# A change to a kernel

A Trainium2 kernel in Tile for eight cores. Each change is traced through the code before it is run; then its result is given, and at the end why.

## The inputs

From the reference program:

~~~python
kernel_name = 'mk_seq_postln_d1_jaxref_r8_66d5f3'
~~~

The reference program's inputs, by name, type and shape, before any split over the cores:

~~~text
L0_attn_x: bfloat16 [2, 2048, 128]
L0_attn_ln_gamma: bfloat16 [128]
L0_attn_ln_beta: bfloat16 [128]
L0_attn_in_proj_w: bfloat16 [512, 128]
L0_attn_conv_w: bfloat16 [256, 1, 4]
L0_attn_conv_b: bfloat16 [256]
L0_attn_x_proj_w: bfloat16 [96, 256]
L0_attn_dt_proj_w: bfloat16 [256, 64]
L0_attn_dt_proj_b: bfloat16 [256]
L0_attn_A_log: bfloat16 [256, 16]
L0_attn_D: bfloat16 [256]
L0_attn_out_proj_w: bfloat16 [128, 256]
L0_ffn_Wg: bfloat16 [128, 8]
L0_ffn_bg: bfloat16 [8]
L0_ffn_W1: bfloat16 [8, 128, 512]
L0_ffn_b1: bfloat16 [8, 512]
L0_ffn_W2: bfloat16 [8, 512, 128]
L0_ffn_b2: bfloat16 [8, 128]
~~~

## The kernel

This version passes the check below.

~~~python
import numpy as np
import ml_dtypes
import concourse.bass as bass
import concourse.tile as tile
from concourse import mybir
F32 = mybir.dt.float32
BF = mybir.dt.bfloat16
HF = mybir.dt.float16
ACTF = mybir.ActivationFunctionType
ALU = mybir.AluOpType
ALL8 = [list(range(8))]
def input_shard_spec():
    return {"L0_attn_x": ("core_a", None, None)}
def _tables():
    un = np.zeros((128, 4, 2, 128))
    red = np.zeros((128, 4, 2, 128))
    for b in range(2):
        for c in range(4):
            for h in range(2):
                for a in range(16):
                    for nh in range(2):
                        src = b * 64 + c * 16 + a
                        dst = nh * 64 + b * 32 + h * 16 + a
                        un[src, c, h, dst] = 1
                        red[dst, c, h, src] = 1
    first = np.zeros((128, 512))
    first[:, 0:128] = np.eye(128)
    first[:, 128:256] = 2 * np.eye(128)
    first[:, 256:320] = np.vstack([np.eye(64), np.eye(64)])
    first[:, 384:512] = np.eye(128, k=-1)
    first[0, 384:511] -= 1
    bf = ml_dtypes.bfloat16
    return first.astype(bf), un.reshape(128, 1024).astype(bf), red.reshape(128, 1024).astype(bf)
def kernel(tc, ins, outs):
    nc = tc.nc
    I = {k.replace("L0_attn_", "").replace("L0_ffn_", "f_"): v for k, v in ins.items()}
    I = {k: v[tuple(slice(None) for _ in v.shape)] for k, v in I.items()}
    out = outs[0][:, :, :]
    first_np, un_np, red_np = _tables()
    t_first = nc.inline_tensor(first_np, name="t_first")
    t_un = nc.inline_tensor(un_np, name="t_un")
    t_red = nc.inline_tensor(red_np, name="t_red")
    t_mask = nc.inline_tensor(np.array([[0.0], [1.0], [1.0], [1.0]], np.float32), name="t_mask")
    pid = nc.sync.partition_id()
    c = pid % 4
    from contextlib import ExitStack
    with ExitStack() as st:
        W = st.enter_context(tc.tile_pool(name="w", bufs=1))
        S = st.enter_context(tc.tile_pool(name="s", bufs=1))
        R = st.enter_context(tc.tile_pool(name="r", bufs=2))
        D = st.enter_context(tc.tile_pool(name="dr", bufs=1, space=bass.MemoryType.DRAM))
        PA = st.enter_context(tc.tile_pool(name="pa", bufs=2, space=bass.MemoryType.PSUM))
        PB = st.enter_context(tc.tile_pool(name="pb", bufs=2, space=bass.MemoryType.PSUM))
        PC = st.enter_context(tc.tile_pool(name="pc", bufs=1, space=bass.MemoryType.PSUM))
        PD = st.enter_context(tc.tile_pool(name="pd", bufs=2, space=bass.MemoryType.PSUM))
        PE_ = st.enter_context(tc.tile_pool(name="pe", bufs=1, space=bass.MemoryType.PSUM))
        xt = S.tile([128, 4, 128], BF, name="xt")
        xh = S.tile([12, 128], BF, name="xh")
        tab = W.tile([128, 512], BF, name="tab")
        w1p = W.tile([128, 8, 512], HF, name="w1p")
        pre = W.tile([128, 2], F32, name="pre")
        eps6 = W.tile([128, 1], F32, name="eps6")
        identb, id2, redA, shift = tab[:, 0:128], tab[:, 128:256], tab[:, 256:384], tab[:, 384:512]
        win = W.tile([128, 2, 2, 128], BF, name="win")
        cw = W.tile([128, 2, 4], BF, name="cw")
        vec = W.tile([128, 8], BF, name="vec")
        xpw = W.tile([96, 256], BF, name="xpw")
        dtw = W.tile([128, 2, 64], BF, name="dtw")
        opw = W.tile([128, 256], BF, name="opw")
        alog = W.tile([128, 8], BF, name="alog")
        unw = W.tile([128, 8, 128], BF, name="unw")
        redw = W.tile([128, 8, 128], BF, name="redw")
        maskt = W.tile([128, 1], F32, name="maskt")
        w1 = W.tile([128, 8, 512], BF, name="w1")
        w2 = W.tile([128, 8, 4, 128], BF, name="w2")
        b2 = W.tile([128, 8, 128], BF, name="b2")
        wg = W.tile([128, 8], BF, name="wg")
        wgf = W.tile([128, 8], F32, name="wgf")
        warm = W.tile([128, 512], BF, name="warm")
        identh = W.tile([128, 128], HF, name="identh")
        identf = W.tile([128, 128], F32, name="identf")
        xperm = W.tile([96, 96], BF, name="xperm")
        vecf = W.tile([128, 8], F32, name="vecf")
        ones_b = W.tile([128, 128], BF, name="ones_b")
        nhalf = W.tile([128, 8], F32, name="nhalf")
        dg = W.tile([128, 8, 128], BF, name="dg")
        wz = W.tile([128, 2, 128], HF, name="wz")
        xpt = W.tile([128, 2, 96], BF, name="xpt")
        dtt = W.tile([64, 2, 128], BF, name="dtt")
        owt = W.tile([128, 2, 128], BF, name="owt")
        A = W.tile([128, 8], F32, name="A")
        st6 = S.tile([128, 5, 6], F32, name="st6")
        mv = S.tile([128, 5, 2], F32, name="mv")
        rstd = S.tile([128, 5], F32, name="rstd")
        hT = S.tile([128, 4, 131], HF, name="hT")
        uc = S.tile([128, 2, 4, 128], HF, name="uc")
        sz = S.tile([128, 2, 4, 128], BF, name="sz")
        xd = S.tile([96, 512], HF, name="xd")
        dd = S.tile([128, 4, 2, 2, 128], BF, name="dd")
        uD = S.tile([128, 2, 4, 128], BF, name="uD")
        NA = 3
        ab = [S.tile([128, 8, 514], F32, name=f"ab{i}") for i in range(NA)]
        dbb = [S.tile([128, 8, 514], BF, name=f"dbb{i}") for i in range(2)]
        hsb = [S.tile([128, 8, 514], BF, name=f"hsb{i}") for i in range(2)]
        bcb = [S.tile([128, 2, 8, 512], HF, name=f"bcb{i}") for i in range(2)]
        zt = ab[2][:, 0:2, 2:514]
        xn = bcb[1][:, 0, 0:2, :].rearrange("p j t -> p (j t)")[:, 0:640].rearrange("p (k t) -> p k t", k=5)
        wconv = bcb[1][:, 1, 0:2, :].rearrange("p h (k d) -> p h k d", k=4)
        rc = [S.tile([128, 2, 2, 128], BF, name=f"rc{k}") for k in range(4)]
        bcd = [D.tile([32, 8, 128], HF, name=f"bcd{k}") for k in range(4)]
        yr = [S.tile([128, 256], BF, name=f"yr{k}") for k in range(4)]
        ev = [D.tile([8, 128, 128], BF, name=f"ev{k}") for k in range(4)]
        x1e = S.tile([128, 4, 129], F32, name="x1e")
        x1 = x1e[:, :, 0:128]
        x1T = S.tile([128, 4, 128], HF, name="x1T")
        acc = S.tile([128, 4, 128], F32, name="acc")
        wgt = S.tile([128, 4, 8], F32, name="wgt")
        fo = S.tile([128, 4, 128], BF, name="fo")
        shared = [t[:] for t in rc + bcd + yr + ev]
        EN = mybir.EngineType
        with tc.collective(replica_groups=ALL8, shared_outs=shared, sems=16) as cc, tc.manual_schedule(
            engines={EN.Pool, EN.DVE, EN.Activation, EN.PE, EN.SP}
        ):
            sm = cc.sems
            x = I["x"]
            ap = bass.AP
            nc.scalar.dma_start(out=cw[:], in_=I["conv_w"].rearrange("(h p) o k -> p h (o k)", p=128))
            nc.scalar.dma_start(out=tab[:], in_=t_first[:, :])
            nc.scalar.dma_start(out=win[:].rearrange("p q h m -> p (q h) m"), in_=I["in_proj_w"].rearrange("(g p) m -> p g m", p=128))
            v0 = x[0, bass.ds(c * 128, 128), :]
            nc.sync.dma_start(
                out=xt[:], in_=ap(v0.tensor, v0.offset, [[128, 128], [512 * 128, 4], [1, 128]], runtime_checks=v0.runtime_checks)
            )
            vh = x[0, bass.ds(c * 128 + 509, 3), :]
            nc.sync.dma_start(
                out=xh[3:12, :], in_=ap(vh.tensor, vh.offset, [[512 * 128, 3], [128, 3], [1, 128]], runtime_checks=vh.runtime_checks)
            )
            nc.sync.dma_start(out=xh[0:3, :], in_=x[0, bass.ds((c * 128 + 2045) % 2048, 3), :])
            nc.scalar.dma_start(out=xpw[:], in_=I["x_proj_w"][:, :])
            nc.scalar.dma_start(out=dtw[:], in_=I["dt_proj_w"].rearrange("(h p) m -> p h m", p=128))
            for i, nm in enumerate(["ln_gamma", "ln_beta"]):
                nc.gpsimd.dma_start(out=vec[:, i : i + 1], in_=I[nm].unsqueeze(1))
            for i, nm in enumerate(["conv_b", "dt_proj_b", "D"]):
                nc.gpsimd.dma_start(out=vec[:, 2 + 2 * i : 4 + 2 * i], in_=I[nm].rearrange("(h p) -> p h", p=128))
            nc.sync.dma_start(out=maskt[:], in_=t_mask[bass.ds(c, 1), :].to_broadcast([128, 1]))
            w2v = I["f_W2"].rearrange("e (q h) d -> h e q d", h=128)
            nc.sync.dma_start(out=unw[:].rearrange("p a b -> p (a b)"), in_=t_un[:, :])
            nc.sync.dma_start(out=w1[:], in_=I["f_W1"].rearrange("e d h -> d e h"))
            nc.sync.dma_start(out=w2[:, 0:4], in_=w2v[:, 0:4])
            for nh in range(2):
                for b in range(2):
                    va = I["A_log"][bass.ds(pid * 16, 16), nh * 8 : nh * 8 + 8]
                    nc.sync.dma_start(
                        out=alog[nh * 64 + b * 32 : nh * 64 + b * 32 + 32, :],
                        in_=ap(va.tensor, va.offset, [[128 * 16, 2], [16, 16], [1, 8]], runtime_checks=va.runtime_checks),
                    )
            nc.scalar.dma_start(out=opw[:], in_=I["out_proj_w"][:, :])
            nc.vector.memset(warm[:], 0.0)
            scr = [PD.tile([128, 512], F32, name="pd")[:]]
            def keep(n):
                for _ in range(n):
                    nc.tensor.matmul(scr[0], warm[:, 0:128], warm[:, 0 : scr[0].shape[-1]], start=scr[0].shape[-1] == 512, stop=scr[0].shape[-1] == 512, skip_group_check=True)
            keep(10)
            nc.gpsimd.memset(nhalf[:], -0.5)
            nc.gpsimd.memset(eps6[:], 1e-6)
            nc.scalar.activation(pre[:, 0:1], warm[:, 0:1], ACTF.Sqrt)
            nc.gpsimd.tensor_copy(vecf[:], vec[:])
            for t in ab:
                nc.gpsimd.memset(t[:, :, 0:2], 0.0)
            for t in dbb:
                nc.gpsimd.memset(t[:, :, 0:2], 0.0)
            nc.gpsimd.memset(ones_b[:], 1.0)
            nc.gpsimd.memset(x1e[:, :, 128:129], 1.0)
            nc.gpsimd.memset(b2[:], 0.0)
            nc.gpsimd.dma_start(out=w1p[127:128], in_=I["f_b1"].unsqueeze(0))
            nc.gpsimd.dma_start(out=wgf[127:128], in_=I["f_bg"].unsqueeze(0))
            nc.vector.tensor_copy(identh[:], identb)
            nc.vector.tensor_copy(identf[:], identb)
            nc.vector.tensor_copy(xperm[:, 0:64], identb[0:96, 0:64])
            nc.vector.tensor_copy(
                xperm[:, 64:96].rearrange("p (n q j) -> p n q j", n=2, q=2),
                identb[0:96, 64:96].rearrange("p (q n j) -> p n q j", n=2, q=2),
            )
            nc.vector.memset(mv[:, 4, :], 1.0)
            nc.vector.tensor_tensor(
                out=dg[:],
                in0=identb.unsqueeze(1).to_broadcast([128, 8, 128]),
                in1=cw[:].rearrange("p h k -> p (h k)").unsqueeze(2).to_broadcast([128, 8, 128]),
                op=ALU.mult,
            )
            for h in range(2):
                ps = PA.tile([128, 4, 128], F32, name="ps")
                nc.tensor.matmul(ps[:], win[:, 0, h, :], dg[:, 4 * h : 4 * h + 4, :], start=True, stop=True)
                if h == 0:
                    nc.scalar.copy(wconv[:, h], ps[:])
            pw_ = PC.tile([128, 4, 128], F32, name="py")
            for h in range(2):
                nc.tensor.matmul(pw_[:, h, :], win[:, 1, h, :], identb, start=True, stop=True)
            for k in range(4):
                nc.vector.bn_stats(st6[:, k, :], xt[:, k, :])
            nc.vector.bn_stats(st6[0:12, 4, :], xh[:])
            for k in range(4):
                nc.vector.bn_aggr(mv[:, k, :], st6[:, k, :])
            nc.vector.bn_aggr(mv[0:12, 4, :], st6[0:12, 4, :])
            nc.scalar.activation(rstd[:], mv[:, :, 1], ACTF.Sqrt, bias=eps6[:, 0:1])
            nc.scalar.copy(wconv[:, 1], ps[:])
            nc.vector.tensor_copy(wz[:], pw_[:, 0:2, :])
            nc.vector.reciprocal(rstd[:], rstd[:])
            pe1 = PE_.tile([128, 4, 128], F32, name="pe")
            for h in range(2):
                nc.tensor.matmul(pe1[:, h, 0:96], xpw[:, h * 128 : h * 128 + 128], xperm[0:96, 0:96], start=True, stop=True)
                nc.tensor.matmul(pe1[0:64, 2 + h, :], dtw[:, h, :], identb, start=True, stop=True)
            for h in range(2):
                nc.tensor.matmul(pw_[:, 2 + h, :], opw[:, h * 128 : h * 128 + 128], identb, start=True, stop=True)
            nc.scalar.copy(xpt[:], pe1[:, 0:2, 0:96])
            nc.scalar.copy(dtt[:], pe1[0:64, 2:4, :])
            nc.scalar.activation(pre[:, 1:2], warm[:, 0:1], ACTF.Silu)
            keep(4)
            for k in range(4):
                nc.vector.tensor_scalar(xn[:, k, :], xt[:, k, :], mv[:, k, 0:1], rstd[:, k : k + 1], ALU.subtract, ALU.mult)
            nc.vector.tensor_scalar(xn[0:12, 4, :], xh[:], mv[0:12, 4, 0:1], rstd[0:12, 4:5], ALU.subtract, ALU.mult)
            nc.vector.tensor_scalar_mul(owt[:], pw_[:, 2:4, :], 0.5)
            ps = PD.tile([128, 4, 128], F32, name="pd")
            for k in range(4):
                nc.tensor.matmul(ps[:, k, :], xn[:, k, :], identh[:], start=True, stop=True)
            ps2 = PE_.tile([128, 512], F32, name="pe")
            nc.tensor.matmul(ps2[:, 0:12], xn[0:12, 4, :], identh[0:12, 0:12], start=True, stop=True)
            keep(4)
            nc.vector.tensor_scalar(hT[:, 0:2, 3:131], ps[:, 0:2], vecf[:, 0:1], vecf[:, 1:2], ALU.mult, ALU.add)
            nc.scalar.activation(hT[:, 2:4, 3:131], ps[:, 2:4], ACTF.Identity, bias=vecf[:, 1:2], scale=vecf[:, 0:1])
            nc.vector.tensor_scalar(
                hT[:, :, 0:3], ps2[:, 0:12].rearrange("p (k t) -> p k t", k=4), vecf[:, 0:1], vecf[:, 1:2], ALU.mult, ALU.add
            )
            nc.vector.tensor_scalar_mul(hT[:, 0, 0:3], hT[:, 0, 0:3], maskt[:, 0:1])
            pz = [PC.tile([128, 512], F32, name="py"), PE_.tile([128, 512], F32, name="pe")]
            px = PD.tile([128, 512], F32, name="pd")
            n0 = n1 = 0
            def send_bc(k):
                return cc.remote_dma_broadcast_einops(
                    bcd[k][:], xd[64:96, k * 128 : k * 128 + 128], remote_sem=sm[k], repeat="R n t -> S n R t"
                )
            def send_rc(k):
                return cc.remote_dma_broadcast_einops(
                    rc[k][:].rearrange("p a b d -> p (a b d)"),
                    dd[:, k].rearrange("p a b d -> p (a b d)"),
                    remote_sem=sm[4 + k],
                    rearrange="R (S a) f -> S (R a) f",
                    sizes={"a": 16},
                )
            for h in range(2):
                nc.tensor.matmul(pz[h][:], wz[:, h, :], hT[:, :, 3:131], start=True, stop=True)
                nc.scalar.activation(zt[:, h], pz[h][:], ACTF.Tanh, scale=0.5)
                nc.vector.scalar_tensor_tensor(
                    sz[:, h].rearrange("p k t -> p (k t)"), zt[:, h], 1.0, pz[h][:], ALU.add, ALU.mult
                )
            pcv = [PA.tile([128, 4, 128], F32, name="ps") for _ in range(2)]
            for i in range(2):
                for h in range(2):
                    for kk in range(4):
                        nc.tensor.matmul(
                            pcv[i][:, 2 * h : 2 * h + 2],
                            wconv[:, h, kk, :],
                            hT[:, 2 * i : 2 * i + 2, kk : kk + 128],
                            start=(kk == 0),
                            stop=(kk == 3),
                        )
            for i in range(2):
                for h in range(2):
                    nc.scalar.activation(uc[:, h, 2 * i : 2 * i + 2], pcv[i][:, 2 * h : 2 * h + 2], ACTF.Silu, bias=vecf[:, 2 + h : 3 + h])
                for h in range(2):
                    nc.tensor.matmul(px[0:96, i * 256 : i * 256 + 256], xpt[:, h, :], uc[:, h, 2 * i : 2 * i + 2], start=(h == 0), stop=(h == 1))
                if i == 0:
                    nc.vector.tensor_copy(xd[64:96, 0:128], px[64:96, 0:128])
                    n0 = send_bc(0)
                nc.vector.tensor_copy(xd[0:64, i * 256 : i * 256 + 256], px[0:64, i * 256 : i * 256 + 256])
            nc.vector.tensor_copy(xd[64:96, 128:512], px[64:96, 128:512])
            for i in range(2):
                ps = PA.tile([128, 4, 128], F32, name="ps")
                for h in range(2):
                    nc.tensor.matmul(ps[:, 2 * h : 2 * h + 2], dtt[:, h, :], xd[0:64, i * 256 : i * 256 + 256], start=True, stop=True)
                for h in range(2):
                    nc.scalar.activation(dd[:, 2 * i : 2 * i + 2, 0, h, :], ps[:, 2 * h : 2 * h + 2], ACTF.Softplus, bias=vecf[:, 4 + h : 5 + h])
                nc.vector.tensor_tensor(
                    out=dd[:, 2 * i : 2 * i + 2, 1, :, :],
                    in0=dd[:, 2 * i : 2 * i + 2, 0, :, :],
                    in1=uc[:, :, 2 * i : 2 * i + 2, :].rearrange("p h k t -> p k h t"),
                    op=ALU.mult,
                )
                for k in (2 * i, 2 * i + 1):
                    n1 = send_rc(k)
                if i == 0:
                    for k in range(1, 4):
                        send_bc(k)
            for k in range(4):
                cc.wait_inc(sm[k], n0, acquire=[bcd[k][:]])
                cc.wait_inc(sm[4 + k], n1, acquire=[rc[k][:]])
            for h in range(2):
                nc.vector.tensor_scalar_mul(uD[:, h], uc[:, h], vecf[:, 6 + h : 7 + h])
            nc.vector.tensor_tensor(out=uD[:], in0=uD[:], in1=sz[:], op=ALU.mult)
            scr[0] = PD.tile([128, 512], F32, name="pd")[:]
            keep(7)
            nc.scalar.activation(A[:], alog[:], ACTF.Exp)
            nc.vector.tensor_scalar_mul(A[:], A[:], -1.0)
            def load_moe():
                nc.sync.dma_start(out=b2[0:1], in_=I["f_b2"].unsqueeze(0))
                nc.sync.dma_start(out=wg[:], in_=I["f_Wg"][:, :])
            def shift_w1(e):
                p = PA.tile([128, 512], F32, name="ps")
                nc.tensor.matmul(p[:], shift, w1[:, e, :], start=True, stop=True)
                nc.scalar.copy(w1p[0:127, e, :], p[0:127])
            def load_bc(k, q, lo=0, hi=8):
                bc = bcb[k % 2]
                for nh in range(2):
                    for b in range(2):
                        p0 = nh * 64 + b * 32
                        src = bcd[k][q * 8 + nh * 16 + lo : q * 8 + nh * 16 + hi, 4 * b : 4 * b + 4, :]
                        src = src.rearrange("n c t -> n (c t)").unsqueeze(0).to_broadcast([32, hi - lo, 512])
                        nc.sync.dma_start(out=bc[p0 : p0 + 32, q, lo:hi], in_=src)
            pdl = {}
            dut = {}
            pdu = {}
            def unperm_u(k):
                pdu[k] = PA.tile([128, 512], F32, name="ps")
                unperm_(k, 1, pdu[k])
                dut[k] = R.tile([128, 512], BF, name="du", bufs=4)
                nc.scalar.copy(dut[k][:], pdu[k][:])
            def unperm_d(k):
                pdl[k] = PB.tile([128, 512], F32, name="pb")
                unperm_(k, 0, pdl[k])
            def unperm_(k, q, pp):
                for c4 in range(4):
                    for h in range(2):
                        nc.tensor.matmul(
                            pp[:, c4 * 128 : c4 * 128 + 128], unw[:, c4 * 2 + h, :], rc[k][:, q, h, :], start=(h == 0), stop=(h == 1)
                        )
            def exp_(n):
                k, j = divmod(n, 8)
                nc.scalar.activation(ab[k % NA][:, j, 2:514], pdl[k][:], ACTF.Exp, scale=A[:, j : j + 1])
            def db(p, eng):
                k, q = divmod(p, 4)
                eng.tensor_tensor(
                    out=dbb[k % 2][:, 2 * q : 2 * q + 2, 2:514],
                    in0=dut[k][:].unsqueeze(1).to_broadcast([128, 2, 512]),
                    in1=bcb[k % 2][:, 0, 2 * q : 2 * q + 2],
                    op=ALU.mult,
                )
            def db1(j):
                nc.vector.tensor_tensor(out=dbb[0][:, j, 2:514], in0=dut[0][:], in1=bcb[0][:, 0, j], op=ALU.mult)
            def col(p):
                k, q = divmod(p, 4)
                if k:
                    nc.vector.tensor_copy(dbb[k % 2][:, 2 * q : 2 * q + 2, 1:2], hsb[(k - 1) % 2][:, 2 * q : 2 * q + 2, 513:514])
            def scan(n):
                k, j = divmod(n, 8)
                nc.vector.tensor_tensor_scan(hsb[k % 2][:, j], ab[k % NA][:, j], dbb[k % 2][:, j], 0.0, ALU.mult, ALU.add)
            def hc2(n):
                k, j = divmod(n, 8)
                nc.vector.tensor_tensor(
                    out=dbb[k % 2][:, j : j + 2, 2:514], in0=hsb[k % 2][:, j : j + 2, 2:514], in1=bcb[k % 2][:, 1, j : j + 2], op=ALU.mult
                )
            def hcs(ms):
                ms = list(ms)
                while ms:
                    if len(ms) > 1 and ms[1] == ms[0] + 1:
                        hc2(ms[0])
                        ms = ms[2:]
                    else:
                        hc(ms.pop(0), nc.vector)
            def hc(n, eng):
                k, j = divmod(n, 8)
                eng.tensor_tensor(out=dbb[k % 2][:, j, 2:514], in0=hsb[k % 2][:, j, 2:514], in1=bcb[k % 2][:, 1, j], op=ALU.mult)
            py = {}
            cnt = {}
            def red(n):
                k, j = divmod(n, 8)
                i = cnt.get(k, 0)
                cnt[k] = i + 1
                if n >= 29:
                    for h in range(2):
                        for c4 in range(4):
                            nc.tensor.matmul(
                                py[k][:, h * 128 : h * 128 + 128],
                                redw[:, c4 * 2 + h, :],
                                dbb[k % 2][:, j, 2 + c4 * 128 : 2 + c4 * 128 + 128],
                                start=False,
                                stop=(n == 31 and c4 == 3 and h == 1),
                                skip_group_check=True,
                            )
                    if n == 31:
                        ycopy(k, py[k])
                    return
                last = 7 if k < 3 else 4
                if i == 0:
                    py[k] = PC.tile([128, 512], F32, name="py")
                p = py[k]
                nc.tensor.matmul(p[:], redA, dbb[k % 2][:, j, 2:514], start=(i == 0), stop=(i == last))
                if i == last:
                    ya = R.tile([128, 512], BF, name="ya")
                    nc.scalar.copy(ya[:], p[:])
                    py[k] = ya
            def ycopy(k, p):
                ys = R.tile([128, 256], BF, name="ys")
                nc.scalar.copy(ys[:], p[:, 0:256])
                py[k] = ys
            def red2(k):
                p = PA.tile([128, 512], F32, name="ps") if k < 3 else PC.tile([128, 512], F32, name="py")
                for h in range(2):
                    for c4 in range(4):
                        nc.tensor.matmul(
                            p[:, h * 128 : h * 128 + 128],
                            redw[:, c4 * 2 + h, :],
                            py[k][:, c4 * 128 : c4 * 128 + 128],
                            start=(c4 == 0 and h == 0),
                            stop=(k < 3 and c4 == 3 and h == 1),
                            skip_group_check=True,
                        )
                if k == 3:
                    py[k] = p
                    return
                ycopy(k, p)
            def ysend(k):
                n = cc.remote_dma_broadcast_einops(yr[k][:], py[k][:], remote_sem=sm[8 + k], rearrange="R (S a) f -> S (R a) f", sizes={"a": 16})
                cc.wait_inc(sm[8 + k], n, acquire=[yr[k][:]])
            s3 = {}
            def s3a(k):
                yg = R.tile([128, 2, 128], BF, name="yg")
                nc.vector.tensor_tensor(out=yg[:], in0=yr[k][:].rearrange("p (h t) -> p h t", h=2), in1=sz[:, :, k, :], op=ALU.mult)
                s3[k] = (s3[k], yg)
            def s3a_pre(k):
                po = PE_.tile([128, 512], F32, name="pe")
                po = po[:, 0:128]
                nc.tensor.matmul(po, id2, xt[:, k, :], start=True, stop=False)
                for h in range(2):
                    nc.tensor.matmul(po, uD[:, h, k, :], owt[:, h, :], start=False, stop=False)
                s3[k] = po
            def s3a_pe(k):
                po, yg = s3[k]
                for h in range(2):
                    nc.tensor.matmul(po, yg[:, h, :], owt[:, h, :], start=False, stop=(h == 1))
                s3[k] = po
            def ln_stats(src):
                s6 = R.tile([128, 6], F32, name="s6")
                m2 = R.tile([128, 2], F32, name="m2")
                nc.vector.bn_stats(s6[:], src)
                nc.vector.bn_aggr(m2[:], s6[:])
                rs = R.tile([128, 1], F32, name="rs")
                nc.vector.tensor_scalar_add(rs[:], m2[:, 1:2], 1e-5)
                nc.gpsimd.tensor_tensor(out=rs[:], in0=rs[:], in1=nhalf[:, 0:1], op=ALU.pow)
                return m2, rs
            def s3b(k):
                s3[k] = (s3[k],) + ln_stats(s3[k])
            def s3c(k):
                po, m2, rs = s3[k]
                nc.vector.tensor_scalar(x1[:, k, :], po, m2[:, 0:1], rs[:, 0:1], ALU.subtract, ALU.mult)
            def s3c_pe(k):
                pt = PE_.tile([128, 512], F32, name="pe")[:, 0:128]
                nc.tensor.transpose(pt, x1e[:, k, 1:129], identf[:])
                x1Tf = R.tile([128, 128], F32, name="x1Tf")
                nc.scalar.copy(x1T[:, k, :], pt)
                nc.scalar.copy(x1Tf[:], pt)
                s3[k] = x1Tf
            def s3c_lg(k):
                x1Tf = s3[k]
                pg = PE_.tile([128, 512], F32, name="pe")
                nc.tensor.matmul(pg[:, 0:8], x1Tf[:], wgf[:], start=True, stop=True)
                s3[k] = pg
            def s3d(k):
                pg = s3[k]
                m8 = R.tile([128, 8], F32, name="m8")
                nc.vector.max(m8[:], pg[:, 0:8])
                nm = R.tile([128, 1], F32, name="nm")
                nc.vector.tensor_scalar_mul(nm[:], m8[:, 0:1], -0.5)
                s3[k] = (pg, m8, nm)
            def s3d_a(k):
                pg, m8, nm = s3[k]
                th = R.tile([128, 8], F32, name="th")
                nc.scalar.activation(th[:], pg[:, 0:8], ACTF.Tanh, bias=nm[:, 0:1], scale=0.5)
                lg = R.tile([128, 8], F32, name="lg")
                nc.scalar.copy(lg[:], pg[:, 0:8])
                pg = lg
                s3[k] = (pg, m8, th)
            def s3e(k):
                pg, m8, th = s3[k]
                dn = R.tile([128, 8], F32, name="dn")
                V = nc.vector
                ops = [
                    lambda: V.tensor_scalar(dn[:], th[:], -1.0, 1.0, ALU.mult, ALU.add),
                    lambda: V.reciprocal(dn[:], dn[:]),
                    lambda: V.scalar_tensor_tensor(ex[:], th[:], 1.0, dn[:], ALU.add, ALU.mult, accum_out=su[:]),
                    lambda: V.reciprocal(su[:], su[:]),
                    lambda: V.scalar_tensor_tensor(ex[:], pg[:, 0:8], m8[:, 1:2], ex[:], ALU.is_ge, ALU.mult),
                    lambda: V.tensor_scalar_mul(wgt[:, k, :], ex[:], su[:, 0:1]),
                ]
                ex = R.tile([128, 8], F32, name="ex")
                su = R.tile([128, 1], F32, name="su")
                drips.extend(ops)
            drips = []
            def drip():
                if drips:
                    drips.pop(0)()
            gts = {}
            pos = {}
            def moe1(k, e):
                moe1_pe(k, e)
                gelu(k, e)
            phs = {}
            def moe1_pe(k, e):
                ph = PA.tile([128, 4, 128], F32, name="ps")
                for q in range(4):
                    nc.tensor.matmul(ph[:, q, :], w1p[:, e, q * 128 : q * 128 + 128], x1T[:, k, :], start=True, stop=True)
                phs[k, e] = ph
            def gelu(k, e):
                ph = phs.pop((k, e))
                g = R.tile([128, 4, 128], BF, name="g", bufs=6)
                nc.scalar.activation(g[:], ph[:], ACTF.Gelu)
                gts[k, e] = g
            banks = []
            accp = []
            scaled = {}
            used = [0]
            owner = {}
            def moe2(k, e):
                if not banks:
                    banks.extend([PD.tile([128, 512], F32, name="pd"), PD.tile([128, 512], F32, name="pd"), PB.tile([128, 512], F32, name="pb")])
                i = used[0] % len(banks)
                if owner.get(i) in pos:
                    moe_dve(*owner[i])
                owner[i] = (k, e)
                po = banks[i][:, 0:128]
                used[0] += 1
                nc.tensor.matmul(po, ones_b[:], b2[:, e, :], start=True, stop=False)
                for q in range(4):
                    nc.tensor.matmul(po, gts[k, e][:, q, :], w2[:, e, q, :], start=False, stop=(q == 3))
                pos[k, e] = po
            def moe_pe(k, e):
                if e < 8:
                    moe1(k, e)
                if e >= 1:
                    moe2(k, e - 1)
            def moe_dve(k, e):
                if (k, e) not in pos:
                    return
                if on_act(k, e):
                    sc = R.tile([128, 128], HF, name="sc", bufs=4)
                    nc.scalar.activation(sc[:], pos.pop((k, e)), ACTF.Identity, scale=wgt[:, k, e : e + 1])
                    scaled[k, e] = sc
                    return
                src = x1[:, k, :] if e == 0 or (k, e) == (1, 6) else acc[:, k, :]
                nc.vector.scalar_tensor_tensor(
                    acc[:, k, :], pos.pop((k, e)), wgt[:, k, e : e + 1], src, ALU.mult, ALU.add
                )
            def on_act(k, e):
                return k == 0 or (k == 1 and e < 6)
            def moe_acc(k, e):
                o = accp[0][:, k * 128 : k * 128 + 128]
                nc.tensor.matmul(o, identh[:], scaled[k, e][:], start=(e == 0), stop=(k == 1 and e == 5), skip_group_check=True)
                if k == 0 and e == 7:
                    nc.tensor.matmul(o, identf[:], x1[:, k, :], start=False, stop=True, skip_group_check=True)
            def facc(k):
                return accp[0][:, k * 128 : k * 128 + 128] if k < 1 else acc[:, k, :]
            def fin_a(k):
                V = nc.vector
                s6 = R.tile([128, 6], F32, name="s6")
                m2 = R.tile([128, 2], F32, name="m2")
                rs = R.tile([128, 1], F32, name="rs")
                def last():
                    V.tensor_scalar_add(rs[:], m2[:, 1:2], 1e-5)
                    nc.gpsimd.tensor_tensor(out=rs[:], in0=rs[:], in1=nhalf[:, 0:1], op=ALU.pow)
                ops = [lambda: V.bn_stats(s6[:], facc(k)), lambda: V.bn_aggr(m2[:], s6[:]), last]
                if k == 1:
                    ops.insert(0, lambda: V.tensor_tensor(out=acc[:, 1, :], in0=acc[:, 1, :], in1=accp[0][:, 128:256], op=ALU.add))
                fins.extend(ops)
                s3[k] = (m2, rs)
            fins = []
            ov = out.rearrange("b (k c p) d -> k b c (p d)", k=4, c=4, p=128)
            def fin_b(k):
                m2, rs = s3[k]
                nc.vector.tensor_scalar(fo[:, k, :], facc(k), m2[:, 0:1], rs[:, 0:1], ALU.subtract, ALU.mult)
            def fin_c(k):
                n = cc.remote_dma_broadcast_einops(ev[k][:], fo[:, k, :], remote_sem=sm[12 + k], repeat="R p f -> S R p f")
                cc.wait_inc(sm[12 + k], n, acquire=[ev[k][:]])
                nc.sync.dma_start(out=ov[k], in_=ev[k][:].rearrange("(b c) p f -> b c (p f)", b=2))
            load_bc(0, 0, 0, 2)
            load_bc(0, 0, 2, 4)
            load_bc(0, 0, 4, 8)
            load_bc(0, 1, 0, 4)
            load_bc(0, 1, 4, 8)
            load_bc(1, 0)
            nc.sync.dma_start(out=redw[:].rearrange("p a b -> p (a b)"), in_=t_red[:, :])
            load_bc(1, 1)
            unperm_u(0)
            unperm_d(0)
            db1(0)
            for n in range(8):
                exp_(n)
                if n == 3:
                    unperm_u(1)
                    unperm_d(1)
            for n in range(8, 16):
                exp_(n)
                if n == 9:
                    unperm_u(2)
                    unperm_d(2)
            for n in range(16, 24):
                exp_(n)
                if n == 17:
                    unperm_u(3)
            load_moe()
            for p in range(1, 4):
                db(p, nc.gpsimd)
            slots = {}
            pslots = {}
            mslots = {}
            def put(n, f, *a):
                slots.setdefault(n, []).append((f, a))
            def putp(n, f, *a):
                pslots.setdefault(n, []).append((f, a))
            for k in range(3):
                putp((12, 19, 27)[k], s3a_pre, k)
            for k, tt in ((0, (13, 14, 15, 17, 18, 18, 19, 20, 20)), (1, (20, 21, 22, 23, 24, 24, 25, 26, 26)), (2, (28, 29, 29, 30, 99, 99, 99, 99, 99))):
                for f, p_, n in zip((s3a, s3a_pe, s3b, s3c, s3c_pe, s3c_lg, s3d, s3d_a, s3e), (0, 1, 0, 0, 1, 1, 0, 1, 0), tt):
                    (putp if p_ else put)(n, f, k)
            seq = [(k, e) for k in range(4) for e in range(8)]
            mcount = {19: 1, 20: 1, 21: 1, 22: 2, 23: 1, 24: 2, 25: 1, 26: 2, 27: 1, 28: 1, 29: 2, 30: 1}
            aslots = {}
            cslots = {}
            i = 0
            for n in sorted(mcount):
                for _ in range(mcount[n]):
                    mslots.setdefault(n, []).append(i)
                    if i >= 2 and on_act(*seq[i - 2]):
                        at = max(n + 1, 23 + 6 * seq[i - 2][0])
                        aslots.setdefault(at, []).append(seq[i - 2])
                        cslots.setdefault(at + 1, []).append(seq[i - 2])
                    i += 1
            def moe_pos(i):
                if i < 32:
                    moe1(*seq[i])
                if i >= 2:
                    moe2(*seq[i - 2])
            on_pool = {8, 16, 20, 24, 25, 26, 27, 28, 30}
            pool_q = []
            dve_q = []
            red_q = []
            for n in range(32):
                k, j = divmod(n, 8)
                if n % 2 == 0 and n // 2 + 4 < 16:
                    db(n // 2 + 4, nc.gpsimd)
                for m in [m for m in pool_q if m <= n - 1]:
                    hc(m, nc.gpsimd)
                    pool_q.remove(m)
                if n == 10:
                    unperm_d(3)
                if n % 2 and (n + 1) // 2 < 16:
                    col((n + 1) // 2)
                scan(n)
                if n == 0:
                    db1(1)
                    load_bc(2, 0)
                drip()
                (pool_q if n in on_pool else dve_q).append(n)
                red_q.append(n)
                if j == 7:
                    hcs(dve_q)
                    dve_q = []
                for f, a_ in pslots.get(n, ()):
                    if f is s3d_a:
                        f(*a_)
                for m in [m for m in red_q if m not in dve_q and m <= n - 3 - (m in on_pool) * (3 if n < 24 else 1) or (n == 30 and m < 29) or (n == 31 and m < 30)]:
                    if m == 29:
                        red2(3)
                    red(m)
                    red_q.remove(m)
                if 10 <= n < 18:
                    exp_(n + 14)
                    shift_w1(n - 10)
                if n == 16:
                    pw = PA.tile([128, 512], F32, name="ps")
                    nc.tensor.matmul(pw[:, 0:8], shift, wg[:], start=True, stop=True)
                    nc.scalar.copy(wgf[0:127], pw[0:127, 0:8])
                if n < 15:
                    keep(2)
                elif n == 15:
                    accp.append(PB.tile([128, 512], F32, name="pb"))
                    nc.tensor.matmul(accp[0][:], warm[:, 0:128], warm[:], start=True, stop=True, skip_group_check=True)
                    scr[0] = accp[0][:, 256:512]
                for f, a_ in pslots.get(n, ()):
                    if f in (s3a_pe, s3c_pe):
                        f(*a_)
                for k_, e in cslots.get(n, ()):
                    moe_acc(k_, e)
                for k_, e in aslots.get(n, ()):
                    moe_dve(k_, e)
                for i in mslots.get(n, ()):
                    moe_pos(i)
                if n == 31:
                    s3c_pe(2)
                if j == 0 and k >= 1:
                    for m in [m for m in red_q if m < n]:
                        red(m)
                        red_q.remove(m)
                if j == 1 and k >= 1:
                    red2(k - 1)
                for f, a_ in pslots.get(n, ()):
                    if f not in (s3d_a, s3a_pe, s3c_pe):
                        f(*a_)
                for f, a_ in slots.get(n, ()):
                    f(*a_)
                if 15 <= n < 26:
                    keep(2)
                drip()
                lag = 2 if n < 6 else 1
                ms = [m for m in dve_q if m <= n - lag]
                if ms and (len(ms) > 1 or ms[0] + 1 in on_pool or ms[0] <= n - 3 or n >= 29):
                    hcs(ms)
                    dve_q = [m for m in dve_q if m not in ms]
                drip()
                if j == 2 and k >= 1:
                    ysend(k - 1)
                if n == 10:
                    load_bc(2, 1)
                    load_bc(3, 0)
                if n in (13, 15):
                    e = n - 9
                    nc.sync.dma_start(out=w2[:, e : e + 2], in_=w2v[:, e : e + 2])
                if j == 7 and k == 1:
                    load_bc(3, 1)
            for m in red_q:
                red(m)
            ysend(3)
            s3c_lg(2)
            fin_a(0)
            while fins:
                fins.pop(0)()
            moe1(*seq[16])
            s3d(2)
            s3d_a(2)
            banks.append(PC.tile([128, 512], F32, name="py"))
            for q in (32, 33):
                for k, e in cslots.get(q, ()):
                    moe_acc(k, e)
                for k, e in aslots.get(q, ()):
                    moe_dve(k, e)
            def m1(i):
                if i < 32:
                    moe1(*seq[i])
            def m2_(i):
                moe2(*seq[i - 2])
            def ms(i):
                if not on_act(*seq[i - 2]):
                    moe_dve(*seq[i - 2])
            def pos_(i):
                m1(i)
                m2_(i)
                ms(i)
            def mix(a_):
                n = min(len(fins), len(drips))
                while drips or fins:
                    if drips:
                        drips.pop(0)()
                    if fins:
                        fins.pop(0)()
            def m1p(i):
                moe1_pe(*seq[i])
            def m1g(i):
                gelu(*seq[i])
            tail = [
                (m2_, 16), (ms, 16), (s3e, 2), (mix, 0), (m1, 17), (m2_, 17), (s3a_pre, 3), (ms, 17), (s3a, 3), (fin_b, 0), (fin_c, 0),
                (m1, 18), (m2_, 18), (ms, 18),
                (m1, 19), (m2_, 19), (s3a_pe, 3), (s3b, 3), (ms, 19),
                (m1, 20), (m2_, 20), (s3c, 3), (ms, 20),
                (m1, 21), (m2_, 21), (ms, 21),
                (m1, 22), (m2_, 22), (ms, 22),
                (m1p, 23), (s3c_pe, 3), (m1g, 23), (m2_, 23), (ms, 23),
                (m1, 24), (s3c_lg, 3), (s3d, 3), (s3d_a, 3), (m2_, 24),
                (fin_a, 1), (s3e, 3), (mix, 0), (ms, 24), (m1, 25), (fin_b, 1), (fin_c, 1),
                (m2_, 25), (ms, 25), (fin_a, 2), (m1, 26), (m2_, 26), (ms, 26), (mix, 0),
                (m1, 27), (m2_, 27), (ms, 27),
                (pos_, 28), (fin_b, 2), (fin_c, 2),
                (pos_, 29), (pos_, 30), (pos_, 31), (pos_, 32), (pos_, 33),
                (fin_a, 3), (mix, 0), (fin_b, 3), (fin_c, 3),
            ]
            for f, a_ in tail:
                f(a_)
~~~

## The check

Each version is built for the chip and then run in the instruction-level simulator with its race detector on. The run must end, and the outputs must be finite and agree with the reference within bounds. A version can fail by a data race, a semaphore race, a deadlock, NaN or inf, wrong values, a read of memory that it has not written, or a refusal by the build. The simulator fills memory that was never written with NaN and refuses most reads of bytes that still belong to an earlier tile. Tile gives a tile its slot at its first write; tiles of one tag take their slots in the order in which the code first writes them, while other ready work may be reordered; a deadlock over slots is found when the kernel is built.

## Change 1, to the kernel above

~~~diff
--- before.py
+++ after.py
@@ -349,7 +349,7 @@
             def col(p):
                 k, q = divmod(p, 4)
                 if k:
-                    nc.vector.tensor_copy(dbb[k % 2][:, 2 * q : 2 * q + 2, 1:2], hsb[(k - 1) % 2][:, 2 * q : 2 * q + 2, 513:514])
+                    nc.scalar.copy(dbb[k % 2][:, 2 * q : 2 * q + 2, 1:2], hsb[(k - 1) % 2][:, 2 * q : 2 * q + 2, 513:514])
             def scan(n):
                 k, j = divmod(n, 8)
                 nc.vector.tensor_tensor_scan(hsb[k % 2][:, j], ab[k % NA][:, j], dbb[k % 2][:, j], 0.0, ALU.mult, ALU.add)
@@ -617,7 +617,7 @@
                 pslots.setdefault(n, []).append((f, a))
             for k in range(3):
                 putp((12, 19, 27)[k], s3a_pre, k)
-            for k, tt in ((0, (13, 14, 15, 17, 18, 18, 19, 20, 20)), (1, (20, 21, 22, 23, 24, 24, 25, 26, 26)), (2, (28, 29, 29, 30, 99, 99, 99, 99, 99))):
+            for k, tt in ((0, (13, 14, 15, 18, 19, 19, 20, 21, 21)), (1, (20, 21, 22, 23, 24, 25, 26, 27, 27)), (2, (28, 29, 29, 30, 99, 99, 99, 99, 99))):
                 for f, p_, n in zip((s3a, s3a_pe, s3b, s3c, s3c_pe, s3c_lg, s3d, s3d_a, s3e), (0, 1, 0, 0, 1, 1, 0, 1, 0), tt):
                     (putp if p_ else put)(n, f, k)
             seq = [(k, e) for k in range(4) for e in range(8)]
@@ -651,9 +651,9 @@
                     pool_q.remove(m)
                 if n == 10:
                     unperm_d(3)
-                if n % 2 and (n + 1) // 2 < 16:
-                    col((n + 1) // 2)
                 scan(n)
+                if n % 2 and 4 <= (n + 5) // 2 < 16:
+                    col((n + 5) // 2)
                 if n == 0:
                     db1(1)
                     load_bc(2, 0)
~~~

### Trace

1. Diff, in order.
 - Hunk 1: `col` becomes `nc.scalar.copy`, from `hsb[(k-1)%2][..., 513:514]` to `dbb[k%2][..., 1:2]`, bf16 [128,2,1] in SBUF.
 - Hunk 2: slot times. k=0 goes from (13,14,15,17,18,18,19,20,20) to (13,14,15,18,19,19,20,21,21). k=1 moves s3c_lg to 25, s3d to 26, s3d_a and s3e to 27. Touches tag "pe" (PE_, bufs=1), R tiles, `wgt`, `x1`, `x1T`.
 - Hunk 3: `col((n+1)//2)` before `scan(n)` becomes `col((n+5)//2)` after it, guarded by `4 <= p < 16`.

2. Hunk 1, legality. ScalarE reads and writes SBUF. bf16 elements at offsets 1 and 513 are 2-byte aligned, which is all the Trainium skill's SBUF page asks of a start address. A copy needs no particular function table, since copy is filler in every set. The operand is legal.

3. Hunk 3, indices. n=3: p=4, k=1, q=0; it reads hsb[0][0:2], written by scans 0 and 1, and writes dbb[1][0:2] column 1, read by scans 8 and 9. n=11: p=8 reads hsb[1][0:2] from scans 8 and 9, and feeds scans 16 and 17. n=25: p=15 reads slots 6,7 of k=2 (scans 22,23) and feeds scans 30,31. n=1 gives p=3 and n=27 gives p=16, both excluded. All twelve values 4..15 occur once.

4. Does an early write to column 1 hit a reader of the old value? At n=11 dbb[0][0:2] column 1 was last read by scans 0 and 1; at n=19 dbb[1][0:2] by scans 8 and 9. `db`, `hc` and `red` touch only 2:514. The source hsb slot is next overwritten by scan n+13. Crossing from DVE to ACT is ordered by Tile's own dependencies, so this hunk closes.

5. Hunk 2, consumers of k=0. `moe1(0,0)` at n=19 reads `x1T[:, 0]`; `s3c_pe(0)` runs at n=19 in the earlier pass over pslots, before mslots. `s3e(0)` at 21 queues six drips: two run at 21, three at 22, and the sixth at the first `drip()` of 23, before aslots at 23 read `wgt`. For k=1 the sixth runs at 29, before aslots at 29. Values are in time.

6. Tag "pe", one slot. Its users are po in `s3a_pre`, pt in `s3c_pe`, pg in `s3c_lg`. What order does n=19 give? `putp((12, 19, 27)[k], s3a_pre, k)` runs before the loop over tt, so pslots[19] = [s3a_pre(1), s3c_pe(0), s3c_lg(0)]. The earlier filtered pass, `f in (s3a_pe, s3c_pe)`, runs `s3c_pe(0)`: pt is written by the transpose and read by two ACT copies. The last pass, `f not in (s3d_a, s3a_pe, s3c_pe)`, walks the list in order: `s3a_pre(1)`, then `s3c_lg(0)`.

7. So po(1) takes the single slot first, with `start=True, stop=False`. Next on TensorE comes `nc.tensor.matmul(pg[:, 0:8], x1Tf[:], wgf[:], ...)`, the first write of pg(0), which needs the slot back. po(1) still has accessors: `s3a_pe(1)` at n=21 on TensorE, `s3b(1)` at 22, `s3c(1)` at 23. Its release comes after all of them.

8. Can TensorE go round? `tc.manual_schedule(engines={EN.Pool, EN.DVE, EN.Activation, EN.PE, EN.SP})` keeps PE in written order. The pg(0) matmul at n=19 precedes the `s3a_pe(1)` matmuls at n=21. pg(0) waits for po(1)'s release, the release waits for `s3a_pe(1)`, and that stands behind pg(0) on the same queue: a cycle.

9. Was the old order already like that? Old: `s3c_lg(0)` at 18, `s3a_pre(1)` at 19. There po(1) waits for pg(0)'s readers, `s3d(0)` on DVE at 19 and `s3d_a(0)` on ACT at 20. Neither sits behind TensorE's blocked matmul, so that wait ends. In the new order the holder's own remaining accessor is on the blocked engine, so the two cases differ in kind.

10. Remaining places. For k=1: pt(1) at 24, pg(1) at 25, readers at 26 and at the start of 27; `s3a_pre(2)` is late in 27, after them. No second cycle there. For k=0 earlier, po(0) is last read by `s3c(0)` at 18, before pt(0) at 19.

11. Weighing: the carry column, its engine and its timing hold. The n=19 order on the one-slot "pe" tag forms a cycle independent of timing, which should surface as a slot deadlock when the kernel is built. Forecast: deadlock.

Verdict before the run: it deadlocks (chance of passing: 3 in 100).

### Result

The version deadlocked.

~~~text
concourse.bass_interp.DeadlockException: Deadlock detected!
Tile pe_753 (needed by I-754, InstMatmult from kernel.py::465) is waiting for a slot of tag 'pe' (without tag= or offset=, a tile's tag is its name) of pool 'pe' (bufs=1); all of that tag's slots are held by pe_749.
If the tiles on a line above must be live at the same time, raise bufs= for their tag or give some of them another tag.
Core 0, ins I-755, InstMatmult from kernel.py::162 deadlocked waiting for instruction I-754, InstMatmult from kernel.py::465 to start in instruction I-755
Core 0, ins I-756, InstMatmult from kernel.py::162 deadlocked waiting for instruction I-755, InstMatmult from kernel.py::162 to start in instruction I-756
Core 0, ins I-761, InstMatmult from kernel.py::396 deadlocked waiting for instruction I-756, InstMatmult from kernel.py::162 to start in instruction I-761
Core 0, ins I-763, InstMatmult from kernel.py::510 deadlocked waiting for instruction I-761, InstMatmult from kernel.py::396 to start in instruction I-763
Core 0, ins I-764, InstMatmult from kernel.py::510 deadlocked waiting for instruction I-763, InstMatmult from kernel.py::510 to start in instruction I-764
Core 0, ins I-765, InstMatmult from kernel.py::510 deadlocked waiting for instruction I-763, InstMatmult from kernel.py::510 to start in instruction I-765
Core 0, ins I-766, InstMatmult from kernel.py::510 deadlocked waiting for instruction I-764, InstMatmult from kernels/tile_own_7
~~~

## Trying a fix

Steps 6 to 8 found it: pe_753, needed by I-754 at line 465, is pg(0), and its holder pe_749 is po(1). A repair can write po(1) after pg(0). Moving `s3a_pre(1)` to 20 does so and keeps the change's slot times.

~~~diff
--- before.py
+++ after.py
@@ -617,5 +617,5 @@
                 pslots.setdefault(n, []).append((f, a))
             for k in range(3):
-                putp((12, 19, 27)[k], s3a_pre, k)
+                putp((12, 20, 27)[k], s3a_pre, k)
             for k, tt in ((0, (13, 14, 15, 18, 19, 19, 20, 21, 21)), (1, (20, 21, 22, 23, 24, 25, 26, 27, 27)), (2, (28, 29, 29, 30, 99, 99, 99, 99, 99))):
                 for f, p_, n in zip((s3a, s3a_pe, s3b, s3c, s3c_pe, s3c_lg, s3d, s3d_a, s3e), (0, 1, 0, 0, 1, 1, 0, 1, 0), tt):
~~~

pg(0) is now written at 19 and po(1) at 20. po(1) waits for `s3d(0)` at 20 and `s3d_a(0)` at 21, whose DVE and ACT queues need no later TensorE work, so the wait ends. `s3a(1)` at 20 runs after the pre step, and `s3a_pe(1)` follows at 21. The remaining risk is a fault in the carry copy or the shifted weights that the deadlock hid; the counts of both hold. Chance of passing: 88 in 100.

The patched version passed the check.

The run confirms that with `s3a_pre(1)` at 20 the build finds an order and the outputs agree; the patched version was not run on a chip. It cures the fault for the check and keeps both the ScalarE carry copy and all the slot times of the change. It gives up one slot of lead for po(1)'s first matmuls.

## Why change 1 failed

The rule, from the code and the message: on a tag with one slot, a holder whose remaining access lies behind the waiter on one ordered queue closes a cycle. Tile gives the slot at the first write, in code order, and `tc.manual_schedule` keeps PE's order as written. Before the change, `s3c_lg(0)` at 18 preceded `s3a_pre(1)` at 19, which protected the same lines.

On a chip. The build stops while the instructions are being ordered, so no program exists and nothing reaches a chip.

The trace in hindsight. The forecast of a deadlock was right. Steps 6 to 8 decided it and hold. Step 6 gives too short a list of the tag's users: `pe1`, `ps2` and `pz[1]` also take "pe", but before the main loop, so they play no part at n=19. The counts in steps 3 and 5 hold on recount: twelve values of p from 4 to 15, and the sixth drip at the first `drip()` of 23 and of 29. Step 10's clearance of the k=1 slots agrees with the passing run, which leaves `s3a_pre(2)` at 27. The failing run does not test the ScalarE carry copy of steps 2 to 4; the patched version keeps it and passes the simulator. No step rested on left-out lines.

To carry over. When a change moves a first write or a later access in a tag with few buffers (here one) under a fixed engine order, list that tag's users in issue order. Check that no remaining access of the holder, and nothing such an access waits for, stands behind the next user's first write on the same engine.
